# A change to a kernel

A Trainium2 kernel in raw Bass for eight cores. Each change is traced through the code before it is run; then its result is given, and at the end why.

## The inputs

From the reference program:

~~~python
kernel_name = 'mk_prb_d1_jaxref_2048_b0e0e7'
def setup_inputs(seed: int = 0):
    np.random.seed(seed)
    _w = jnp.asarray
    def _L0_attn_setup():
        import jax, jax.numpy as jnp
        import numpy as np
        key = jax.random.key(seed)
        k1, k2, k3, k4 = jax.random.split(key, 4)
        B, S, E, A = (4, 4096, 2048, 2048)
        scale = 1.0 / np.sqrt(E)
        return {'embedded': jax.random.normal(k1, (B, S, E), dtype=jnp.float32), 'Wk': jax.random.normal(k2, (A, E), dtype=jnp.float32) * scale, 'Wq': jax.random.normal(k3, (A, E), dtype=jnp.float32) * scale, 'Wv': jax.random.normal(k4, (A, E), dtype=jnp.float32) * scale}
    _L0_attn_in = _L0_attn_setup()
    def _L0_ffn_setup():
        import jax, jax.numpy as jnp
        import numpy as np
        LHS_BITS = 8
        RHS_BITS = 8
        def fake_quant(x, bits, axes):
            qmax = 2.0 ** (bits - 1) - 1.0
            amax = jnp.max(jnp.abs(x), axis=axes, keepdims=True)
            scale = jnp.where(amax > 0, amax / qmax, jnp.ones_like(amax))
            q = jnp.clip(jnp.round(x / scale), -qmax, qmax) * scale
            return x + jax.lax.stop_gradient(q - x)
        key = jax.random.key(seed)
        k1, k2, k3 = jax.random.split(key, 3)
        B, S, D, F = (4, 2048, 2048, 2048)
        x = jax.random.normal(k1, (B, S, D), dtype=jnp.float32)
        kernel = jax.random.normal(k2, (D, F), dtype=jnp.float32) * (1.0 / np.sqrt(D))
        bias = jax.random.normal(k3, (F,), dtype=jnp.float32) * 0.02
        return {'x': x, 'kernel': kernel, 'bias': bias}
    _L0_ffn_in = _L0_ffn_setup()
    _d = {
        "L0_attn_embedded": _L0_attn_in["embedded"],
        "L0_attn_Wk": _L0_attn_in["Wk"],
        "L0_attn_Wq": _L0_attn_in["Wq"],
        "L0_attn_Wv": _L0_attn_in["Wv"],
        "L0_ffn_kernel": _L0_ffn_in["kernel"],
        "L0_ffn_bias": _L0_ffn_in["bias"],
    }
    _x0 = _d["L0_attn_embedded"]
    _d["L0_attn_embedded"] = jax.random.normal(jax.random.fold_in(jax.random.key(seed), 1), (4, 4096, 2048), dtype=_x0.dtype)
    del _x0
    return _d
~~~

## The kernel

This version passes the check below. Parts that the changes do not touch are left out, as marked.

~~~python
import math
import numpy as np
from contextlib import ExitStack
import concourse.bass as bass
import concourse.mybir as mybir
from concourse.bass_utils import run_bass_kernel_spmd
F32 = mybir.dt.float32
BF16 = mybir.dt.bfloat16
AF = mybir.ActivationFunctionType
ALU = mybir.AluOpType
AX = mybir.AxisListType
S = 4096
E = 2048
NCH = E // 128
NT = S // 256
# ... lines 16 to 22 left out
POOL_W = CONST_W + 204 * KB
ORDER = [("D", 0), ("D", 1), ("F", 0), ("H", 0), ("F", 1), ("D", 2), ("H", 1), ("F", 2), ("D", 3), ("H", 2),
# ... lines 25 to 33 stand in the diff
    def __init__(self, pool_h, ps_h):
        self.f = pool_h.ap()
# ... lines 36 to 39 left out
        self.base = {"X": CONST_W, "Q": CONST_W + 64 * KB, "R": CONST_W + 128 * KB}
    def const(self, n):
        o = self.off
        self.off = o + (n + 3) // 4 * 4
        assert self.off <= CONST_W
        return self.f[:, o:o + n]
    def f32(self, region, kb, n):
        o = self.base[region] + kb * KB
        return self.f[:, o:o + n]
    def bf16(self, region, kb, n):
        o = 2 * (self.base[region] + kb * KB)
        return self.b[:, o:o + n]
    def bank(self, b, n=512):
        return self.ps[:, 512 * b:512 * b + n]
    def bankb(self, b, n=1024):
        return self.psb[:, 1024 * b:1024 * b + n]
def buffers(m):
    v = Names()
    v.identf = m.const(128)
    o = m.off
    m.const(64)
    v.identb = m.b[:, 2 * o:2 * o + 128]
    v.srow = m.const(NT)
    v.sy = m.const(NT)
    v.st6 = [m.const(24), m.const(24)]
    v.mv = [m.const(2), m.const(2)]
    v.small = [m.const(8), m.const(8)]
    v.ysmall = [m.const(4), m.const(4)]
# ... lines 68 to 84 stand in the diff
    v.nxb = m.bf16("R", 64, E)
# ... lines 86 to 94 stand in the diff
    v.y = [m.f32("R", 40 + 8 * k, E) for k in range(2)]
    v.nyb = [m.bf16("R", 56 + 4 * k, E) for k in range(2)]
    v.xo = [m.f32("X", 32 + 8 * k, E) for k in range(2)]
    v.xob = [m.bf16("X", 48 + 4 * k, E) for k in range(2)]
    v.xoT = m.bf16("X", 56, 2 * E)
    v.ring = [m.bf16("X", 16 * k, 4 * E) for k in range(4)]
    v.qo = [m.bf16("R", 16, 4 * E), m.bf16("R", 0, 4 * E)]
    v.xf = [m.f32("R", 32 + 8 * k, E) for k in range(4)]
    v.ny = [m.bf16("R", 64 + 4 * k, E) for k in range(2)]
    v.masks = m.f32("R", 72, 768)
    v.s = m.f32("Q", 0, 64 * KB).rearrange("p (b j k) -> p b j k", j=4, k=512)
    v.sb = m.bf16("Q", 0, 128 * KB).rearrange("p (b j k) -> p b j k", j=4, k=1024)
    v.tmp = [m.f32("Q", 56 + 2 * k, 512) for k in range(2)]
    return v
def semaphores(sem):
# ... lines 110 to 124 stand in the diff
    s.ring = [sem("ring%d_loaded" % k) for k in range(4)]
    s.ringw = [sem("ring%d_wv_loaded" % k) for k in range(4)]
    s.qp = [sem("qp%d_loaded" % k) for k in range(2)]
    s.xf = [sem("xin%d_loaded" % k) for k in range(4)]
    s.ny = [sem("nyin%d_loaded" % k) for k in range(2)]
    s.st = [sem("stage%d_stored" % k) for k in range(3)]
    s.xns = [sem("xn%d_stored" % k) for k in range(2)]
    s.nxs = sem("nxT_stored")
    s.xto = sem("xnT_own_stored")
# ... lines 134 to 137 left out
    s.pA = sem("pe_m_jobs")
    s.pB = sem("pe_q_jobs")
# ... lines 140 to 142 left out
    s.pF = sem("pe_pv_items")
    s.pH = sem("pe_out_jobs")
    s.ptr = sem("pe_transposed")
    s.pmx = sem("pe_max_transposed")
# ... lines 147 to 153 stand in the diff
    s.aon = sem("act_other_normalised")
    s.any = sem("act_ny_cast")
# ... lines 156 to 158 left out
    s.dch = sem("dve_chain")
    s.dbn = sem("dve_stats")
    s.dmv = sem("dve_variance")
    s.dxn = sem("dve_xn")
    s.dt = sem("dve_nx_scaled")
# ... lines 164 to 170 stand in the diff
    s.don = sem("dve_other_stats")
    s.dS = sem("dve_scores_copied")
    s.dneg = sem("dve_negmax")
# ... lines 174 to 179 stand in the diff
    return [(b, j) for b in range(2 * G + 2) for j in range(4) if b <= 2 * G or j >= 2]
def score_jobs_before(G):
# ... lines 182 to 196 left out
    n = sum(len(exps(g, i)) for g in range(G) for i in range(4))
    return n + sum(len(exps(G, i)) for i in range(j + 1))
# ... lines 199 to 204 stand in the diff
    items = []
    released = [None] * 4
    uses = {}
    def add(stage, G, part, done):
        r = len(items)
        z = (0, 1, 2, 0, 1, 3)[r] if r < 6 else (2, 0, 1, 3)[(r - 6) % 4]
        loaded = (s.ringw if stage == "H" else s.ring)[z]
        uses[(stage == "H", z)] = uses.get((stage == "H", z), 0) + 1
        items.append((stage, G, part, z, loaded, 32 * uses[(stage == "H", z)], released[z]))
        released[z] = done
    for stage, G in ORDER:
        if stage == "D":
            jobs = score_jobs(G)
            for b in range(2 * G + 2):
# ... lines 219 to 226 stand in the diff
    return items
def p_places(stage, G):
    if (stage, G) not in P_PLACES:
# ... lines 230 to 239 left out
    for stage, G in ORDER:
# ... lines 241 to 250 left out
def build_nc():
    nc = bass.Bass("TRN2", target_bir_lowering=False)
    d = Names()
    d.xo = nc.dram_tensor("xo", [NT, 128, E], F32, kind="ExternalInput").ap()
    d.xx = nc.dram_tensor("xx", [NT, 128, E], F32, kind="ExternalInput").ap()
    d.wq0 = nc.dram_tensor("wq0", [128, 16, 1024], F32, kind="ExternalInput").ap()
# ... lines 257 to 274 stand in the diff
        m = Mem(pool_h, ps_h)
        u = buffers(m)
        s = semaphores(lambda name: es.enter_context(nc.semaphore(name)))
# ... lines 278 to 293 left out
            def _(e):
                vector_program(e, m, u, s)
# ... lines 296 to 303 stand in the diff
    if released:
        q.wait_ge(released[0], released[1])
    if stage == "D":
        d3 = chunk3(dst, 512)
        q.dma_start(out=d3[:, :, 0:256], in_=d.xnTo[part]).then_inc(loaded, 16)
        q.dma_start(out=d3[:, :, 256:512], in_=d.xnTx[part]).then_inc(loaded, 16)
# ... lines 310 to 322 stand in the diff
        q.wait_ge(s.xto, 64 * (G + 1))
# ... lines 324 to 350 stand in the diff
    for n in range(4):
        load_nx(n)
    q.wait_ge(s.pB, 64)
# ... lines 354 to 364 left out
    q.wait_ge(s.aon, NT)
# ... lines 366 to 368 left out
    for r in range(3, len(items)):
        stage, G, part = items[r][0:3]
        if r == 5:
            q.wait_ge(s.xtx, 128)
            for k in range(2):
                q.wait_ge(s.xns[k], 256)
        if stage == "D" and part == 0 and G >= 2:
# ... lines 376 to 379 left out
    for j in range(4):
        q.wait_ge(s.dout, 60 + j + 1)
# ... lines 382 to 426 stand in the diff
    g.wait_ge(s.pB, 64)
    load_other(0)
    load_other(1)
    for n in range(NT):
# ... lines 431 to 437 left out
    def rows(t, z):
        return t[4 * (z // 4):4 * (z // 4) + 4, :, 512 * (z % 4):512 * (z % 4) + 512].rearrange("j p k -> p j k")
    def load_xf(t):
        g.dma_start(out=chunk3(u.xf[t % 4], 512), in_=rows(d.xo, t)).then_inc(s.xf[t % 4], 16)
    def load_ny(t):
        g.dma_start(out=chunk3(u.ny[t % 2], 512), in_=rows(d.nyS, t)).then_inc(s.ny[t % 2], 16)
    g.wait_ge(s.any, NT)
# ... lines 445 to 449 left out
    g.wait_ge(s.gadd, 4 * NT)
# ... lines 451 to 453 left out
    for t in range(15):
# ... lines 455 to 458 left out
        g.dma_start(out=rows(d.out, t), in_=chunk3(u.xf[t % 4], 512)).then_inc(s.out[t % 4], 16)
# ... lines 460 to 466 left out
def tensor_program(t, m, u, s):
    copied = [None] * 8
    def bank_free(b):
        if copied[b]:
            t.wait_ge(copied[b][0], copied[b][1])
    def transpose_tile(src, k):
        for h in range(2):
            bank_free(6 + h)
            for c in range(8):
                p = t.transpose(m.bankb(6 + h)[:, 128 * c:128 * c + 128],
# ... lines 477 to 515 stand in the diff
        if e == 0:
# ... lines 517 to 543 stand in the diff
        if f == 0:
            t.wait_ge(s.nxl[n % 4], 16 * (n // 4 + 1))
        for c in range(NCH):
            p = t.matmul(m.bank(b), u.nxl[n % 4][:, 128 * c:128 * c + 128],
                         u.nk[:, E * c + 512 * f:E * c + 512 * f + 512], start=c == 0, stop=c == NCH - 1)
        p.then_inc(s.pC, 1)
        copied[b] = (s.dC, i + 1)
# ... lines 551 to 553 left out
    t.wait_ge(s.aon, NT)
# ... lines 555 to 558 left out
    def ring_loaded():
        t.wait_ge(items[r][4], items[r][5])
        return u.ring[items[r][3]]
# ... lines 562 to 572 left out
    for stage, G in ORDER:
        places, Ge = p_places(stage, G)
        if stage == "D":
            for i, (b, j) in enumerate(score_jobs(G)):
# ... lines 577 to 583 left out
                for c in range(NCH):
                    lhs = u.qo[G % 2][:, 512 * c + 128 * j:512 * c + 128 * j + 128]
# ... lines 586 to 588 left out
                    else:
                        p = t.matmul(m.bank(bk), lhs, keys[:, c, :], start=c == 0, stop=c == NCH - 1)
                    if c == NCH - 1:
# ... lines 592 to 594 left out
                copied[bk] = (s.dS, score_jobs_before(G) + i + 1)
                if j == 3:
# ... lines 597 to 606 stand in the diff
                        rhs = u.sb[:, home(G, b), j0:4, 512 + 128 * k:512 + 128 * k + 128]
                        for e in range(4):
                            if b == 0 and k == 0:
                                bank_free(bk + e)
                            out = chunk3(m.bank(bk + e), 128)[:, j0:4, :]
# ... lines 612 to 618 stand in the diff
        else:
            for i in range(16):
                a, j = i // 4, i % 4
                bk = job_bank[(stage, G, i)]
                bank_free(bk)
# ... lines 624 to 635 left out
                copied[bk] = (s.dH, 16 * G + i + 1)
                if j == 3:
                    r += 1
def scalar_program(a, d, m, u, s):
# ... lines 640 to 669 stand in the diff
                a.wait_ge(s.xto, 16 * n)
# ... lines 671 to 688 stand in the diff
            a.wait_ge(s.xto, 16 * NT)
        if i >= 3:
            a.wait_ge(s.st[i % 3], 16 * (i // 3))
# ... lines 692 to 701 stand in the diff
        if n >= 2:
            a.wait_ge(s.nys[n % 2], 16 * (n // 2))
# ... lines 704 to 712 left out
    for n in range(NT):
        if n:
            cast_ny(n - 1)
        root(NT + n)
        a.wait_ge(s.don, n + 1)
        if n >= 2:
            a.wait_ge(s.ptr, 64 + 2 * (n - 1))
            a.wait_ge(s.xns[n % 2], 16 * (NT // 2 + n // 2))
# ... lines 721 to 727 stand in the diff
    other_transposed(NT - 1)
    job_bank, slab_bank = job_banks()
    for stage, G in ORDER:
        places, Ge = p_places(stage, G)
        for i in range(len(places)):
# ... lines 733 to 735 left out
            dst = u.sb[:, home(Ge, b), j, 512:1024]
            if half_block(Ge, j, b):
                a.activation(dst.rearrange("p (a t k) -> p a t k", a=2, t=2)[:, :, 0, :],
                             chunk3(m.bankb(6 + k % 2, 256), 128), AF.Copy).then_inc(s.aE, 1)
            else:
                a.activation(dst, m.bankb(6 + k % 2, 512), AF.Copy).then_inc(s.aE, 1)
# ... lines 742 to 750 left out
        elif stage == "F" and G:
            done = pv_items_before(G)
            for es in range(4):
                done += len(pv_items(G)) // 4
                a.wait_ge(s.pF, done)
                for e in range(4):
                    c = 4 * es + e
                    a.activation(u.qo[G % 2][:, 512 * c:512 * c + 512], m.bank(slab_bank[(G, es)] + e),
                                 AF.Copy).then_inc(s.aF, 1)
def vector_program(v, m, u, s):
    k = 0
    def stats(n, x, loaded, count):
        v.wait_ge(loaded, count)
        for q in range(4):
            p = v.bn_stats(u.st6[n % 2][:, 6 * q:6 * q + 6], x[:, 512 * q:512 * q + 512])
        p.then_inc(s.dbn, 1)
        v.wait_ge(s.dbn, n + 1)
        v.bn_aggr(u.mv[n % 2], u.st6[n % 2]).then_inc(s.dmv, 1)
    def amax_scales(k, am, am2, rec, r127, scale):
        v.scalar_tensor_tensor(am2, am, 0.0, am, op0=ALU.is_equal, op1=ALU.add).then_inc(s.dch, 1)
        v.wait_ge(s.dch, k + 1)
        v.reciprocal(rec, am2).then_inc(s.dch, 1)
        v.tensor_scalar(scale, am2, 1.0 / 127.0, None, op0=ALU.mult)
        v.wait_ge(s.dch, k + 2)
        v.tensor_scalar(r127, rec, 127.0, None, op0=ALU.mult).then_inc(s.dch, 1)
# ... lines 776 to 789 stand in the diff
        v.wait_ge(s.dch, k + 1)
        v.tensor_scalar(x, x, u.mv[n % 2][:, 0:1], rstd, op0=ALU.subtract, op1=ALU.mult).then_inc(s.dxn, 1)
        v.wait_ge(s.dxn, n + 1)
# ... lines 793 to 837 stand in the diff
    v.wait_ge(s.dch, k + 1)
    k = amax_scales(k + 1, am, am2, rec, r127, scale)
    v.tensor_scalar(u.bqb, u.bqb, r127, MAGIC, op0=ALU.mult, op1=ALU.add).then_inc(s.dch, 1)
# ... lines 841 to 847 stand in the diff
        for f in range(4):
# ... lines 849 to 851 left out
            v.scalar_tensor_tensor(y[:, 512 * f:512 * f + 512], m.bank((4 * n + f) % 6), u.srow[:, n:n + 1],
                                   u.scb[:, 512 * f:512 * f + 512], op0=ALU.mult, op1=ALU.mult).then_inc(s.dC, 1)
            if f == 0:
                stats(NT + n, u.xo[n % 2], s.xo[n % 2], 16 * (n // 2 + 1))
            if f == 1:
                sd, rstd, nmr = (u.small[n % 2][:, i:i + 1] for i in range(3))
                v.wait_ge(s.asd, NT + n + 1)
                v.reciprocal(rstd, sd).then_inc(s.dch, 1)
                v.wait_ge(s.dch, k + 1)
                v.tensor_scalar(nmr, u.mv[n % 2][:, 0:1], rstd, -1.0, op0=ALU.mult, op1=ALU.mult).then_inc(s.don, 1)
                k += 1
        v.wait_ge(s.gadd, 4 * n + 4)
        v.tensor_scalar(y, y, 0.0, 0.0, op0=ALU.max, op1=ALU.max, accum_out=am).then_inc(s.dch, 1)
        v.wait_ge(s.dch, k + 1)
        k = amax_scales(k + 1, am, am2, rec, ry, u.sy[:, n:n + 1])
        v.tensor_scalar(y, y, ry, MAGIC, op0=ALU.mult, op1=ALU.add).then_inc(s.dy, 1)
    job_bank, slab_bank = job_banks()
    v.wait_ge(s.masks, 16)
    for stage, G in ORDER:
        bm, neg, l, rsc = (z[G % 2] for z in (u.bm, u.neg, u.l, u.rsc))
        if stage == "D":
            jobs = score_jobs(G)
            first = score_jobs_before(G)
            for i, (b, j) in enumerate(jobs):
# ... lines 876 to 878 left out
                if b == 2 * G + j // 2:
                    w, o = (256, 0) if half_block(G, j, b) else (512, 256)
                    sd = u.s[:, home(G, b), j, 0:w]
                    v.tensor_add(sd, m.bank(bk, w), u.masks[:, o:o + w]).then_inc(s.dS, 1)
                    v.wait_ge(s.dS, first + i + 1)
                    v.reduce_max(acc, sd, axis=AX.X).then_inc(s.dch, 1)
# ... lines 885 to 888 left out
                if j == 3 and b >= 2 * G:
                    h = b - 2 * G
                    v.wait_ge(s.dS, first + i + 1)
                    v.wait_ge(s.dch, k)
                    v.tensor_reduce(neg[:, 2 * h:2 * h + 2], chunk3(bm, 8)[:, 2 * h:2 * h + 2, 0:b + 1], axis=AX.X,
                                    op=ALU.max, negate=True).then_inc(s.dch, 1)
                    v.wait_ge(s.dch, k + 1)
                    v.tensor_scalar(neg[:, 2 * h:2 * h + 2], neg[:, 2 * h:2 * h + 2], RSQ, None,
                                    op0=ALU.mult).then_inc(s.dneg, 1)
                    k += 1
        elif stage == "F":
            if G == 0:
                done = pv_items_before(G)
                for es in range(4):
                    done += len(pv_items(G)) // 4
                    v.wait_ge(s.pF, done)
                    for e in range(4):
                        c = 4 * es + e
                        v.tensor_copy(u.qo[G % 2][:, 512 * c:512 * c + 512],
                                      m.bank(slab_bank[(G, es)] + e)).then_inc(s.dF, 1)
        else:
            l2 = chunk3(l, 2)
            v.wait_ge(s.aexp, exps_until(G, 3))
            v.tensor_add(rsc, l2[:, :, 0], l2[:, :, 1]).then_inc(s.dch, 1)
            v.wait_ge(s.dch, k + 1)
            v.reciprocal(rsc, rsc).then_inc(s.dch, 1)
            v.wait_ge(s.dch, k + 2)
            v.tensor_scalar(rsc, rsc, 1.0e4, None, op0=ALU.mult).then_inc(s.dch, 1)
            k += 3
            for i in range(16):
# ... lines 919 to 924 left out
                v.scalar_tensor_tensor(xf, u.ny[z % 2][:, 512 * j:512 * j + 512], u.sy[:, 4 * G + j:4 * G + j + 1],
                                       xf, op0=ALU.mult, op1=ALU.add).then_inc(s.dch, 1)
                k += 1
                v.wait_ge(s.pH, h + 1)
                v.wait_ge(s.dch, k)
                v.tensor_scalar(u.tmp[h % 2], m.bank(job_bank[(stage, G, i)]), rsc[:, j:j + 1], MAGIC,
                                op0=ALU.mult, op1=ALU.add).then_inc(s.dH, 1)
                v.wait_ge(s.dH, h + 1)
                v.tensor_scalar(u.tmp[h % 2], u.tmp[h % 2], MAGIC, 1.0e-4,
                                op0=ALU.subtract, op1=ALU.mult).then_inc(s.dch, 1)
                v.wait_ge(s.dch, k + 1)
                v.tensor_add(xf, xf, u.tmp[h % 2]).then_inc(s.dout, 1)
                k += 1
def make_inputs(x, Wk, Wq, Wv, fk, fb):
    B = x.shape[0]
    wq0 = np.ascontiguousarray(Wq[:, :1024].reshape(16, 128, 1024).transpose(1, 0, 2))
# ... lines 941 to 947 stand in the diff
    zero = np.zeros((128, 128), dtype=np.float32)
    masks = []
    for par in (0, 1):
        last = zero if par else zero + np.float32(NEGBIG)
        masks.append(np.ascontiguousarray(np.concatenate([tri, last, zero, tri, zero, last], axis=1)))
    in_maps = []
    for core in range(2 * B):
# ... lines 955 to 964 left out
    for core in range(2 * B):
# ... lines 966 to 975 left out
        np.asarray(L0_attn_Wk, dtype=np.float32),
        np.asarray(L0_attn_Wq, dtype=np.float32),
        np.asarray(L0_attn_Wv, dtype=np.float32),
        np.asarray(L0_ffn_kernel, dtype=np.float32),
        np.asarray(L0_ffn_bias, dtype=np.float32))
# ... lines 981 to 985 left out
~~~

## The check

Each version is built for the chip and then run in the instruction-level simulator with its race detector on. The run must end, and the outputs must be finite and agree with the reference within bounds. A version can fail by a data race, a semaphore race, a deadlock, NaN or inf, wrong values, a read of memory that it has not written, or a refusal by the build. The simulator fills memory that was never written with NaN and refuses most reads of bytes that still belong to an earlier tile.

## Change 1, to the kernel above

~~~diff
--- before.py
+++ after.py
@@ -25,9 +25,12 @@
          ("F", 3), ("H", 3)]
 P_PLACES = {("D", 1): (0, range(4, 10), (8,)), ("H", 0): (1, range(1, 15), (8,)),
             ("H", 1): (2, range(4, 15), (5, 11)), ("H", 2): (3, range(5, 15), (4, 9, 14))}
-PIECES = [(0, 1), (1, 1), (2, 2), (4, 2), (6, 2), (8, 2), (10, 2), (12, 2), (14, 2)]
-XN_JOB = [24 + 38 * n // 15 for n in range(NT)]
+WK_PIECES = [(0, 2), (2, 2), (4, 4), (8, 4), (12, 4)]
+WQ_PIECES = [(0, 1), (1, 1), (2, 2), (4, 2), (6, 2), (8, 2), (10, 2), (12, 2), (14, 1), (15, 1)]
+A_JOBS = [(q, e) for q in range(4) for e in range(8)] + [(q, e) for e in range(8, 16) for q in range(4)]
+XN_JOB = [21 + 39 * n // 15 for n in range(NT)]
 B_BANKS = (0, 1, 2, 3, 6, 7)
+FK_BUF = (1, 2, 0, 3)
 class Names:
     pass
 class Mem:
@@ -68,17 +71,18 @@
     v.bsmall = m.const(8)
     v.eps = m.const(1)
     v.nmagic = m.const(1)
-    v.colmax = m.const(2)
-    v.colrec = m.const(2)
-    v.scales = [m.const(4), m.const(4)]
-    v.rcb = [m.const(256), m.const(256)]
+    v.colmax = m.const(1)
+    v.colrec = m.const(1)
+    v.colm2 = m.const(1)
+    v.cm = [m.const(128), m.const(128)]
+    v.ones = m.const(128)
     v.bm = [m.const(32), m.const(32)]
     v.neg = [m.const(4), m.const(4)]
     v.l = [m.const(8), m.const(8)]
     v.rsc = [m.const(4), m.const(4)]
-    v.wq0 = m.bf16("Q", 0, 16 * 1024)
-    v.wq = [m.bf16("Q", 32 + 4 * e, E) for e in range(8)]
-    v.wk = [m.bf16("R", 16 * k, 4 * E) for k in range(2)]
+    v.wk = [m.bf16("Q", 16 * k, 4 * E) for k in range(4)]
+    v.wq0 = m.bf16("R", 0, 16 * 1024)
+    v.wq = [m.bf16("X", 56, E), m.bf16("X", 60, E)] + [m.bf16("R", 16 + 4 * (k % 4), E) for k in range(6)]
     v.m = [m.bf16("X", 4 * e, E) for e in range(16)]
     v.x = [m.f32("R", 32 + 8 * k, E) for k in range(3)]
     v.xnb = [m.bf16("R", 56 + 4 * k, E) for k in range(2)]
@@ -86,9 +90,10 @@
     v.nxT = m.bf16("R", 68, E)
     v.xTs = m.bf16("R", 72, E)
     v.xnT = [m.bf16("R", 16 * k, 4 * E) for k in range(2)]
-    v.fk = [m.f32("R", 32 + 16 * k, 2 * E) for k in range(2)]
+    v.fk = [m.f32("R", 32 + 8 * k, E) for k in FK_BUF]
     v.scb = m.f32("R", 64, E)
     v.stage = [m.bf16("R", 72 + k, 512) for k in range(3)]
+    v.spread = m.f32("R", 75, 256)
     v.nk = m.bf16("Q", 0, 16 * E)
     v.bqb = m.f32("R", 32, E)
     v.nxl = [m.bf16("R", 4 * k, E) for k in range(4)]
@@ -110,15 +115,15 @@
     s = Names()
     s.ident = sem("ident_loaded")
     s.identb = sem("identb_loaded")
-    s.wq0 = [sem("wq_piece%d_loaded" % z) for z in range(len(PIECES))]
-    s.wk0 = [sem("wk_piece%d_loaded" % z) for z in range(len(PIECES))]
-    s.wq = [sem("wq%d_loaded" % e) for e in range(8)]
-    s.wk = [sem("wk%d_loaded" % k) for k in range(3)]
+    s.wq0 = [sem("wq_piece%d_loaded" % z) for z in range(len(WQ_PIECES))]
+    s.wk0 = [sem("wk_piece%d_loaded" % z) for z in range(len(WK_PIECES))]
+    s.wk1 = [sem("wk1_piece%d_loaded" % z) for z in range(4)]
+    s.wk = [sem("wk%d_loaded" % k) for k in (2, 3)]
+    s.wq = [sem("wq%d_loaded" % e) for e in range(8, 16)]
     s.x = [sem("x%d_loaded" % k) for k in range(3)]
     s.xnT = [sem("xnT%d_loaded" % k) for k in range(2)]
-    s.fk = [sem("fk%d_loaded" % k) for k in range(2)]
+    s.fk = [sem("fk%d_loaded" % k) for k in range(4)]
     s.bias = sem("bias_loaded")
-    s.rows = sem("rows_bounced")
     s.nxl = [sem("nx%d_loaded" % k) for k in range(4)]
     s.xo = [sem("xother%d_loaded" % k) for k in range(2)]
     s.masks = sem("masks_loaded")
@@ -147,7 +152,6 @@
     s.aM = sem("act_m_evicted")
     s.aQ = sem("act_q_evicted")
     s.asd = sem("act_root")
-    s.axn = sem("act_xn_cast")
     s.anx = sem("act_nx_cast")
     s.atr = sem("act_transposes_copied")
     s.ank = sem("act_nk_cast")
@@ -164,7 +168,7 @@
     s.dmx = sem("dve_fk_max")
     s.drd = sem("dve_max_reduced")
     s.dsc = sem("dve_scales")
-    s.drow = sem("dve_scale_rows")
+    s.dM = sem("dve_m_evicted")
     s.dfk = sem("dve_fk_scaled")
     s.dC = sem("dve_ffn_read")
     s.dy = sem("dve_y_scaled")
@@ -174,6 +178,7 @@
     s.dF = sem("dve_pv_copied")
     s.dH = sem("dve_out_read")
     s.dout = sem("dve_out_ready")
+    s.gxn = sem("pool_xn_cast")
     s.gadd = sem("pool_bias_added")
     return s
 def score_jobs(G):
@@ -199,6 +204,8 @@
 def pv_items(G):
     nb = 2 * G + 2
     return [(es, b, min(4, nb - b)) for es in range(4) for b in range(0, nb, 4)]
+def pv_per_item(G):
+    return 2 if G == 0 else 1
 def pv_items_before(G):
     return sum(len(pv_items(g)) for g in range(G))
 def ring_items(s):
@@ -219,8 +226,10 @@
                 done = 1 + max(i for i, job in enumerate(jobs) if job[0] == b)
                 add("D", G, b, (s.pD, score_jobs_before(G) + done))
         elif stage == "F":
-            for i, part in enumerate(pv_items(G)):
-                add("F", G, part, (s.pF, pv_items_before(G) + i + 1))
+            n = pv_per_item(G)
+            parts = pv_items(G)
+            for i in range(0, len(parts), n):
+                add("F", G, parts[i], (s.pF, pv_items_before(G) + i + n))
         else:
             for a in range(4):
                 add("H", G, a, (s.pH, 16 * G + 4 * a + 4))
@@ -257,18 +266,17 @@
     d.wq1 = nc.dram_tensor("wq1", [8, 128, 16, 128], F32, kind="ExternalInput").ap()
     d.wk = nc.dram_tensor("wk", [4, 128, 16, 512], F32, kind="ExternalInput").ap()
     d.wv = nc.dram_tensor("wv", [4, 128, 16, 512], F32, kind="ExternalInput").ap()
-    d.fker = nc.dram_tensor("fker", [8, 128, 16, 256], F32, kind="ExternalInput").ap()
+    d.fker = nc.dram_tensor("fker", [16, 128, 16, 128], F32, kind="ExternalInput").ap()
     d.fbias = nc.dram_tensor("fbias", [1, E], F32, kind="ExternalInput").ap()
     d.masks = nc.dram_tensor("masks", [128, 768], F32, kind="ExternalInput").ap()
     d.ident = nc.dram_tensor("ident", [128, 128], F32, kind="ExternalInput").ap()
     d.out = nc.dram_tensor("out", [NT, 128, E], F32, kind="ExternalOutput").ap()
-    d.xnS = nc.dram_tensor("xnS", [S, E], BF16, kind="Internal").ap()
+    d.xnS = nc.dram_tensor("xnS", [4, 128, S // 128, 512], BF16, kind="Internal").ap()
     d.xnTo = nc.dram_tensor("xnTo", [8, 128, 16, 256], BF16, kind="Internal").ap()
     d.xnTx = nc.dram_tensor("xnTx", [8, 128, 16, 256], BF16, kind="Internal").ap()
     d.qpS = nc.dram_tensor("qpS", [4, 128, 16, 512], BF16, kind="Internal").ap()
     d.nxS = nc.dram_tensor("nxS", [NT, 128, E], BF16, kind="Internal").ap()
     d.nyS = nc.dram_tensor("nyS", [NT, 128, E], BF16, kind="Internal").ap()
-    d.rowS = nc.dram_tensor("rowS", [8, 4, 128], F32, kind="Internal").ap()
     with ExitStack() as es:
         pool_h = es.enter_context(nc.sbuf_tensor("pool", [128, POOL_W], F32))
         ps_h = es.enter_context(nc.psum_tensor("pspool", [128, 4096], F32))
@@ -296,8 +304,6 @@
     return nc
 def chunk3(ap, k):
     return ap.rearrange("p (c k) -> p c k", k=k)
-def chunk3(ap, k):
-    return ap.rearrange("p (c k) -> p c k", k=k)
 def ring_load(q, d, u, item):
     stage, G, part, z, loaded, _, released = item
     dst = u.ring[z]
@@ -310,13 +316,16 @@
     elif stage == "F":
         es, b, nb = part
         for h in range(2):
-            rows = d.xnS[512 * b + 256 * nb * h:512 * b + 256 * nb * (h + 1), 512 * es:512 * es + 512]
-            q.dma_start(out=chunk3(dst[:, 1024 * nb * h:1024 * nb * (h + 1)], 512),
-                        in_=rows.rearrange("(k p) e -> p k e", p=128)).then_inc(loaded, 16)
+            n = 2 * nb * pv_per_item(G)
+            slab, k = (es + h, 4 * b) if G == 0 else (es, 4 * b + n * h)
+            q.dma_start(out=chunk3(dst[:, 512 * n * h:512 * n * (h + 1)], 512),
+                        in_=d.xnS[slab, :, k:k + n, :]).then_inc(loaded, 16)
     else:
         for h in range(2):
             q.dma_start(out=chunk3(dst[:, 4096 * h:4096 * h + 4096], 512),
                         in_=d.wv[part, :, 8 * h:8 * h + 8, :]).then_inc(loaded, 16)
+def store_xn(q, d, s, src, k, kt):
+    q.dma_start(out=d.xnS[:, :, kt, :].rearrange("s p k -> p s k"), in_=chunk3(src, 512)).then_inc(s.xns[k % 2], 16)
 def sync_program(q, d, u, s):
     q.dma_start(out=u.identf, in_=d.ident).then_inc(s.ident, 16)
     def load_xnT(G):
@@ -324,27 +333,32 @@
         for b in (2 * G, 2 * G + 1):
             q.dma_start(out=chunk3(u.xnT[G % 2], 512)[:, :, 256 * (b % 2):256 * (b % 2) + 256],
                         in_=d.xnTo[b]).then_inc(s.xnT[G % 2], 16)
-    def bounce_scales(z):
-        q.wait_ge(s.drow, z + 1)
-        q.dma_start(out=d.rowS[z], in_=u.rcb[z % 2][0:4, 0:128]).then_inc(s.rows, 16)
-        q.wait_ge(s.rows, 48 * z + 16)
-        for h, dst in ((0, u.scb[:, 256 * z:256 * z + 256]), (2, u.rcb[z % 2])):
-            q.dma_start(out=dst, in_=d.rowS[z:z + 1, h:h + 2, :].rearrange("o h p -> o (h p)").partition_broadcast(128)
-                        ).then_inc(s.rows, 16)
+    def load_x(n):
+        if n >= 3:
+            q.wait_ge(s.anx, n - 2)
+        q.dma_start(out=u.x[n % 3], in_=d.xo[n]).then_inc(s.x[n % 3], 16)
     def load_nx(n):
         q.dma_start(out=u.nxl[n % 4], in_=d.nxS[n]).then_inc(s.nxl[n % 4], 16)
     def load_qp(G):
         q.dma_start(out=u.qo[G % 2], in_=d.qpS[G].rearrange("p c k -> p (c k)")).then_inc(s.qp[G % 2], 16)
-    q.wait_ge(s.pA, 48)
-    load_xnT(0)
+    q.wait_ge(s.wk[0], 16)
+    load_x(0)
+    load_x(1)
+    q.wait_ge(s.wk[1], 16)
+    load_x(2)
+    for n in range(NT):
+        if 3 <= n + 2 < NT:
+            load_x(n + 2)
+        q.wait_ge(s.gxn, n + 1)
+        store_xn(q, d, s, u.xnb[n % 2], n, 4 * (n // 2) + n % 2)
+        if n == 10:
+            q.wait_ge(s.pA, 48)
+            load_xnT(0)
     q.wait_ge(s.pA, 64)
     load_xnT(1)
-    for z in range(8):
-        bounce_scales(z)
-        if z in (1, 4):
-            G = 2 if z == 1 else 3
-            q.wait_ge(s.pB, 16 * (G - 1))
-            load_xnT(G)
+    for G in (2, 3):
+        q.wait_ge(s.pB, 16 * (G - 1))
+        load_xnT(G)
     items = ring_items(s)
     q.wait_ge(s.pB, 48)
     q.wait_ge(s.nxs, 16 * NT)
@@ -382,45 +396,76 @@
         q.dma_start(out=d.out[NT - 4 + j, :, 1536:2048], in_=u.xf[3][:, 512 * j:512 * j + 512]).then_inc(s.outl, 16)
     q.wait_ge(s.outl, 64)
 def gpsimd_program(g, d, u, s):
-    def load_wq(e):
-        g.dma_start(out=chunk3(u.wq[e], 128), in_=d.wq1[e]).then_inc(s.wq[e], 16)
-    def load_wk(q):
-        g.dma_start(out=chunk3(u.wk[q % 2], 512), in_=d.wk[q]).then_inc(s.wk[q - 1], 16)
-    def load_x(n):
-        if n >= 3:
-            g.wait_ge(s.anx, n - 2)
-        g.dma_start(out=u.x[n % 3], in_=d.xo[n]).then_inc(s.x[n % 3], 16)
-    for z, (c, n) in enumerate(PIECES):
+    def load_wk0(z):
+        c, n = WK_PIECES[z]
         g.dma_start(out=chunk3(u.wk[0][:, 512 * c:512 * (c + n)], 512), in_=d.wk[0, :, c:c + n, :]
                     ).then_inc(s.wk0[z], 16)
+    def load_wq0(z):
+        c, n = WQ_PIECES[z]
         g.dma_start(out=chunk3(u.wq0[:, 1024 * c:1024 * (c + n)], 1024), in_=d.wq0[:, c:c + n, :]
                     ).then_inc(s.wq0[z], 16)
-    for e in range(8):
+    def load_wq(e):
+        g.dma_start(out=chunk3(u.wq[e - 8], 128), in_=d.wq1[e - 8]).then_inc(s.wq[e - 8], 16)
+    def cast_xn(n):
+        g.wait_ge(s.dxn, n + 1)
+        if n >= 2:
+            g.wait_ge(s.ptr, 4 * (n - 2) + 2)
+            g.wait_ge(s.xns[n % 2], 16 * (n // 2))
+        g.tensor_copy(u.xnb[n % 2], u.x[n % 3]).then_inc(s.gxn, 1)
+    load_wk0(0)
+    load_wq0(0)
+    load_wq0(1)
+    load_wk0(1)
+    load_wq0(2)
+    load_wk0(2)
+    load_wq0(3)
+    load_wq0(4)
+    load_wk0(3)
+    load_wq0(5)
+    load_wq0(6)
+    load_wk0(4)
+    load_wq0(7)
+    load_wq0(8)
+    load_wq0(9)
+    for z in range(4):
+        g.dma_start(out=chunk3(u.wk[1][:, 2048 * z:2048 * z + 2048], 512), in_=d.wk[1, :, 4 * z:4 * z + 4, :]
+                    ).then_inc(s.wk1[z], 16)
+    for k in (2, 3):
+        g.dma_start(out=chunk3(u.wk[k], 512), in_=d.wk[k]).then_inc(s.wk[k - 2], 16)
+    load_wq(8)
+    load_wq(9)
+    g.dma_start(out=u.identb, in_=d.ident).then_inc(s.identb, 16)
+    for n in range(5):
+        cast_xn(n)
+    g.wait_ge(s.pA, 32)
+    for e in range(10, 14):
         load_wq(e)
-    load_wk(1)
-    for n in range(3):
-        load_x(n)
-    g.dma_start(out=u.identb, in_=d.ident).then_inc(s.identb, 16)
-    g.wait_ge(s.pA, 16)
-    load_wk(2)
-    for n in range(3, 6):
-        load_x(n)
-    g.wait_ge(s.pA, 32)
-    load_wk(3)
-    for n in range(6, NT):
-        load_x(n)
+    for n in range(5, 10):
+        cast_xn(n)
+    g.wait_ge(s.pA, 44)
+    load_wq(14)
+    cast_xn(10)
+    g.wait_ge(s.pA, 48)
+    load_wq(15)
     def load_fk(z):
-        g.dma_start(out=chunk3(u.fk[z % 2], 256), in_=d.fker[z]).then_inc(s.fk[z % 2], 16)
-    g.wait_ge(s.anx, NT)
+        g.dma_start(out=chunk3(u.fk[z % 4], 128), in_=d.fker[z]).then_inc(s.fk[z % 4], 16)
+    for n in range(11, 15):
+        cast_xn(n)
+    g.wait_ge(s.anx, 14)
     load_fk(0)
-    g.wait_ge(s.ptr, 4 * NT)
+    cast_xn(15)
+    g.wait_ge(s.anx, 15)
+    load_fk(1)
+    g.wait_ge(s.anx, 16)
+    load_fk(2)
+    g.wait_ge(s.ptr, 4 * NT - 2)
     for k in range(2):
         g.wait_ge(s.xns[k], 128)
-    load_fk(1)
-    for z in range(2, 8):
-        g.wait_ge(s.ank, z - 1)
+    load_fk(3)
+    for z in range(4, 16):
+        g.wait_ge(s.ank, z - 3)
         load_fk(z)
-    g.wait_ge(s.ank, 7)
+    g.wait_ge(s.ank, 15)
     g.dma_start(out=u.bqb, in_=d.fbias.partition_broadcast(128)).then_inc(s.bias, 16)
     def load_other(n):
         g.dma_start(out=u.xo[n % 2], in_=d.xx[n]).then_inc(s.xo[n % 2], 16)
@@ -477,39 +522,52 @@
                                 src[:, 1024 * h + 128 * c:1024 * h + 128 * c + 128], u.identb)
             p.then_inc(s.ptr, 1)
             copied[6 + h] = (s.atr, k + h + 1)
-    for z, (c0, n) in enumerate(PIECES):
-        t.wait_ge(s.wk0[z], 16)
-        t.wait_ge(s.wq0[z], 16)
-        for c in range(c0, c0 + n):
+    def m_evicted(i):
+        if i < 16:
+            return (s.dM if i % 2 else s.aM, i // 2 + 1)
+        return (s.aM, i - 7)
+    for q in range(2):
+        for c in range(NCH):
+            if q == 0:
+                for z, (c0, n) in enumerate(WK_PIECES):
+                    if c == c0:
+                        t.wait_ge(s.wk0[z], 16)
+                for z, (c0, n) in enumerate(WQ_PIECES):
+                    if c == c0:
+                        t.wait_ge(s.wq0[z], 16)
+            elif c % 4 == 0:
+                t.wait_ge(s.wk1[c // 4], 16)
             for e in range(8):
+                if c == 0:
+                    bank_free(e)
                 p = t.matmul(m.bank(e), u.wq0[:, 1024 * c + 128 * e:1024 * c + 128 * e + 128],
-                             u.wk[0][:, 512 * c:512 * c + 512], start=c == 0, stop=c == NCH - 1)
+                             u.wk[q][:, 512 * c:512 * c + 512], start=c == 0, stop=c == NCH - 1)
                 if c == NCH - 1:
                     p.then_inc(s.pA, 1)
-                    copied[e] = (s.aM, e + 1)
-    for i in range(8, 64):
-        q, e, b = i // 16, i % 16, i % 6
+                    copied[e] = m_evicted(8 * q + e)
+    for i in range(16, 64):
+        (q, e), b = A_JOBS[i], i % 6
         bank_free(b)
-        if q == 0:
+        if i in (16, 24):
+            t.wait_ge(s.wk[q - 2], 16)
+        if e >= 8 and q == 0:
             t.wait_ge(s.wq[e - 8], 16)
-        elif e == 0:
-            t.wait_ge(s.wk[q - 1], 16)
         for c in range(NCH):
             lhs = u.wq0[:, 1024 * c + 128 * e:1024 * c + 128 * e + 128] if e < 8 else \
                 u.wq[e - 8][:, 128 * c:128 * c + 128]
-            p = t.matmul(m.bank(b), lhs, u.wk[q % 2][:, 512 * c:512 * c + 512], start=c == 0, stop=c == NCH - 1)
+            p = t.matmul(m.bank(b), lhs, u.wk[q][:, 512 * c:512 * c + 512], start=c == 0, stop=c == NCH - 1)
         p.then_inc(s.pA, 1)
-        copied[b] = (s.aM, i + 1)
+        copied[b] = m_evicted(i)
+        if i - 2 in XN_JOB:
+            n = XN_JOB.index(i - 2)
+            t.wait_ge(s.anx, n + 1)
+            transpose_tile(u.nxb, 4 * n + 2)
         if i in XN_JOB:
             n = XN_JOB.index(i)
             if n == 0:
                 t.wait_ge(s.identb, 16)
-            t.wait_ge(s.axn, n + 1)
+            t.wait_ge(s.gxn, n + 1)
             transpose_tile(u.xnb[n % 2], 4 * n)
-        if i - 1 in XN_JOB:
-            n = XN_JOB.index(i - 1)
-            t.wait_ge(s.anx, n + 1)
-            transpose_tile(u.nxb, 4 * n + 2)
     for i in range(64):
         G, e, b = i // 16, i % 16, B_BANKS[i % 6]
         bank_free(b)
@@ -517,27 +575,28 @@
             t.wait_ge(s.xnT[G % 2], 32 * (G // 2 + 1))
         for c in range(NCH):
             if i == 0 and c == NCH - 1:
-                t.wait_ge(s.aM, 64)
+                t.wait_ge(s.aM, 56)
+                t.wait_ge(s.dM, 8)
             p = t.matmul(m.bank(b), u.m[c][:, 128 * e:128 * e + 128], u.xnT[G % 2][:, 512 * c:512 * c + 512],
                          start=c == 0, stop=c == NCH - 1)
         p.then_inc(s.pB, 1)
         copied[b] = (s.aQ, i + 1)
-        if i % 6 == 1 and 7 <= i <= 49:
-            z = i // 6 - 1
+        if i % 3 == 2 and i <= 47:
+            z = i // 3
             if z == 0:
                 t.wait_ge(s.ident, 16)
             t.wait_ge(s.dmx, z + 1)
             bank_free(4 + z % 2)
+            t.transpose(m.bank(4 + z % 2, 128), u.cm[z % 2], u.identf).then_inc(s.pmx, 1)
+        if i % 3 == 1 and 4 <= i <= 49:
+            z = (i - 4) // 3
+            t.wait_ge(s.dsc, z + 1)
             for h in range(2):
-                p = t.transpose(m.bank(4 + z % 2)[:, 128 * h:128 * h + 128],
-                                u.scb[:, 256 * z + 128 * h:256 * z + 128 * h + 128], u.identf)
+                p = t.transpose(m.bank(4 + z % 2)[:, 128 + 128 * h:256 + 128 * h], u.spread[:, 128 * h:128 * h + 128],
+                                u.identf)
             p.then_inc(s.pmx, 1)
-        if i % 6 == 2 and 8 <= i <= 50:
-            z = i // 6 - 1
-            t.wait_ge(s.dsc, z + 1)
-            t.transpose(m.bank(4 + z % 2)[0:4, 256:384], u.scales[z % 2], u.identf).then_inc(s.pmx, 1)
-            copied[4 + z % 2] = (s.drow, z + 1)
-    t.wait_ge(s.ank, 8)
+            copied[4 + z % 2] = (s.dfk, z + 1)
+    t.wait_ge(s.ank, 16)
     for i in range(64):
         n, f, b = i // 4, i % 4, i % 6
         bank_free(b)
@@ -597,10 +656,10 @@
                     r += 1
         elif stage == "F":
             t.wait_ge(s.aE, p_groups_before(G + 1))
-            for es, b0, nb in pv_items(G):
+            for i, (es, b0, nb) in enumerate(pv_items(G)):
                 last = b0 + nb == 2 * G + 2
                 bk = slab_bank[(G, es)]
-                xn = chunk3(ring_loaded(), 512)
+                xn = chunk3(ring_loaded(), 512)[:, 8 * (es % 2) if G == 0 else 0:16, :]
                 for b in range(b0, b0 + nb):
                     for k in range(4):
                         j0 = 0 if b < 2 * G else 2 * (b - 2 * G) + k % 2
@@ -612,7 +671,7 @@
                             p = t.matmul(out, xn[:, 4 * (b - b0) + k, 128 * e:128 * e + 128], rhs,
                                          start=b == 0 and k == 0, stop=last and b == b0 + nb - 1 and k == 3)
                 p.then_inc(s.pF, 1)
-                r += 1
+                r += (i + 1) % pv_per_item(G) == 0
                 if last:
                     for e in range(4):
                         copied[bk + e] = pv_copied(s, G, 4 * es + e)
@@ -640,30 +699,28 @@
     def root(n):
         a.wait_ge(s.dmv, n + 1)
         a.activation(u.small[n % 2][:, 0:1], u.mv[n % 2][:, 1:2], AF.Sqrt, bias=1e-5).then_inc(s.asd, 1)
-    def store_xn(src, k, kt):
-        a.dma_start(out=d.xnS[128 * kt:128 * kt + 128, :], in_=src).then_inc(s.xns[k % 2], 16)
     def copy_transposed(dst, k):
         for h in range(2):
             a.wait_ge(s.ptr, k + h + 1)
             a.activation(dst[:, 8 * h:8 * h + 8, :], chunk3(m.bankb(6 + h), 128), AF.Copy).then_inc(s.atr, 1)
         a.wait_ge(s.atr, k + 2)
-    def cast_xn(n):
-        a.wait_ge(s.dxn, n + 1)
-        if n >= 2:
-            a.wait_ge(s.ptr, 4 * (n - 2) + 2)
-            a.wait_ge(s.xns[n % 2], 16 * (n // 2))
-        a.activation(u.xnb[n % 2], u.x[n % 3], AF.Copy).then_inc(s.axn, 1)
-        a.wait_ge(s.axn, n + 1)
-        store_xn(u.xnb[n % 2], n, 4 * (n // 2) + n % 2)
     def cast_nx(n):
         a.wait_ge(s.dt, n + 1)
         if n:
             a.wait_ge(s.ptr, 4 * n)
         a.activation(u.nxb, u.x[n % 3], AF.Copy, bias=-MAGIC).then_inc(s.anx, 1)
     for i in range(64):
-        a.wait_ge(s.pA, i + 1)
-        a.activation(u.m[i % 16][:, 512 * (i // 16):512 * (i // 16) + 512], m.bank(i if i < 8 else i % 6),
-                     AF.Copy).then_inc(s.aM, 1)
+        if i >= 16 or i % 2 == 0:
+            q, e = A_JOBS[i]
+            a.wait_ge(s.pA, i + 1)
+            a.activation(u.m[e][:, 512 * q:512 * q + 512], m.bank(i % 8 if i < 16 else i % 6), AF.Copy
+                         ).then_inc(s.aM, 1)
+        if i - 2 in XN_JOB:
+            n = XN_JOB.index(i - 2)
+            if n:
+                a.wait_ge(s.nxs, 16 * n)
+            copy_transposed(chunk3(u.nxT, 128), 4 * n + 2)
+            a.dma_start(out=d.nxS[n], in_=u.nxT).then_inc(s.nxs, 16)
         if i in XN_JOB:
             n = XN_JOB.index(i)
             if n:
@@ -671,18 +728,9 @@
             copy_transposed(chunk3(u.xTs, 128), 4 * n)
             a.dma_start(out=d.xnTo[n // 2, :, :, 128 * (n % 2):128 * (n % 2) + 128],
                         in_=chunk3(u.xTs, 128)).then_inc(s.xto, 16)
-        if i - 1 in XN_JOB:
-            n = XN_JOB.index(i - 1)
-            if n:
-                a.wait_ge(s.nxs, 16 * n)
-            copy_transposed(chunk3(u.nxT, 128), 4 * n + 2)
-            a.dma_start(out=d.nxS[n], in_=u.nxT).then_inc(s.nxs, 16)
+            cast_nx(n)
         if i + 3 in XN_JOB:
             root(XN_JOB.index(i + 3))
-        if i + 2 in XN_JOB:
-            cast_xn(XN_JOB.index(i + 2))
-        if i + 1 in XN_JOB:
-            cast_nx(XN_JOB.index(i + 1))
     for i in range(64):
         a.wait_ge(s.pB, i + 1)
         if i == 0:
@@ -692,10 +740,10 @@
         a.activation(u.stage[i % 3], m.bank(B_BANKS[i % 6]), AF.Copy).then_inc(s.aQ, 1)
         a.wait_ge(s.aQ, i + 1)
         a.dma_start(out=d.qpS[i // 16, :, i % 16, :], in_=u.stage[i % 3]).then_inc(s.st[i % 3], 16)
-        if i % 6 == 2 and 14 <= i <= 56:
-            z = (i - 14) // 6
+        if i % 3 == 2 and 8 <= i <= 53:
+            z = (i - 8) // 3
             a.wait_ge(s.dfk, z + 1)
-            a.activation(chunk3(u.nk, E)[:, :, 256 * z:256 * z + 256], chunk3(u.fk[z % 2], 256), AF.Copy,
+            a.activation(chunk3(u.nk, E)[:, :, 128 * z:128 * z + 128], chunk3(u.fk[z % 4], 128), AF.Copy,
                          bias=-MAGIC).then_inc(s.ank, 1)
     def cast_ny(n):
         a.wait_ge(s.dy, n + 1)
@@ -721,7 +769,7 @@
         a.activation(u.xob[n % 2], u.xo[n % 2], AF.Identity, scale=u.small[n % 2][:, 1:2],
                      bias=u.small[n % 2][:, 2:3]).then_inc(s.aon, 1)
         a.wait_ge(s.aon, n + 1)
-        store_xn(u.xob[n % 2], n, 4 * (n // 2) + 2 + n % 2)
+        store_xn(a, d, s, u.xob[n % 2], n, 4 * (n // 2) + 2 + n % 2)
         if n:
             other_transposed(n - 1)
     cast_ny(NT - 1)
@@ -776,14 +824,17 @@
         v.wait_ge(s.dch, k + 3)
         return k + 3
     v.memset(u.eps, 1e-5)
+    v.memset(u.ones, 1.0)
     v.memset(u.nmagic, -MAGIC)
     v.memset(u.l[0], 0.0)
     v.memset(u.l[1], 0.0)
-    stats(0, u.x[0], s.x[0], 16)
+    for i in range(1, 16, 2):
+        q, e = A_JOBS[i]
+        v.wait_ge(s.pA, i + 1)
+        v.tensor_copy(u.m[e][:, 512 * q:512 * q + 512], m.bank(i % 8)).then_inc(s.dM, 1)
     for n in range(NT):
-        if n + 1 < NT:
-            stats(n + 1, u.x[(n + 1) % 3], s.x[(n + 1) % 3], 16 * ((n + 1) // 3 + 1))
         x = u.x[n % 3]
+        stats(n, x, s.x[n % 3], 16 * (n // 3 + 1))
         sd, rstd, am, am2, rec, r127 = (u.small[n % 2][:, i:i + 1] for i in (0, 1, 3, 4, 5, 6))
         v.wait_ge(s.asd, n + 1)
         v.reciprocal(rstd, sd).then_inc(s.dch, 1)
@@ -793,45 +844,45 @@
         v.reduce_max(am, x, axis=AX.X, apply_absolute_value=True).then_inc(s.dch, 1)
         v.wait_ge(s.dch, k + 2)
         k = amax_scales(k + 2, am, am2, rec, r127, u.srow[:, n:n + 1])
-        v.wait_ge(s.axn, n + 1)
+        v.wait_ge(s.gxn, n + 1)
         v.tensor_scalar(x, x, r127, MAGIC, op0=ALU.mult, op1=ALU.add).then_inc(s.dt, 1)
     def slab_max(z):
-        if z == 0:
-            v.wait_ge(s.ptr, 4 * NT)
-            v.wait_ge(s.nxs, 16 * NT)
-        v.wait_ge(s.fk[z % 2], 16 * (z // 2 + 1))
-        v.tensor_reduce(u.scb[:, 256 * z:256 * z + 256], u.fk[z % 2].rearrange("p (c f) -> p f c", c=16), axis=AX.X,
+        v.wait_ge(s.fk[z % 4], 16 * (z // 4 + 1))
+        if z >= 2:
+            v.wait_ge(s.pmx, 2 * z - 3)
+        v.tensor_reduce(u.cm[z % 2], u.fk[z % 4].rearrange("p (c f) -> p f c", c=16), axis=AX.X,
                         op=ALU.max, apply_absolute_value=True).then_inc(s.dmx, 1)
     def slab_scales(z, k):
-        sc = u.scales[z % 2]
         v.wait_ge(s.pmx, 2 * z + 1)
-        v.tensor_reduce(u.colmax, chunk3(m.bank(4 + z % 2, 256), 128), axis=AX.X, op=ALU.max).then_inc(s.drd, 1)
+        v.reduce_max(u.colmax, m.bank(4 + z % 2, 128), axis=AX.X).then_inc(s.drd, 1)
         v.wait_ge(s.drd, z + 1)
-        v.scalar_tensor_tensor(u.colmax, u.colmax, 0.0, u.colmax, op0=ALU.is_equal, op1=ALU.add).then_inc(s.dch, 1)
+        if z == 0:
+            v.wait_ge(s.xto, 16 * NT)
+        v.scalar_tensor_tensor(u.colm2, u.colmax, 0.0, u.colmax, op0=ALU.is_equal, op1=ALU.add).then_inc(s.dch, 1)
         v.wait_ge(s.dch, k + 1)
-        v.reciprocal(u.colrec, u.colmax).then_inc(s.dch, 1)
-        v.tensor_scalar(sc[:, 0:2], u.colmax, 1.0 / 127.0, None, op0=ALU.mult)
+        v.reciprocal(u.colrec, u.colm2).then_inc(s.dch, 1)
+        v.tensor_scalar(u.spread[:, 128:256], u.ones, u.colm2, 1.0 / 127.0, op0=ALU.mult, op1=ALU.mult)
         v.wait_ge(s.dch, k + 2)
-        v.tensor_scalar(sc[:, 2:4], u.colrec, 127.0, None, op0=ALU.mult).then_inc(s.dsc, 1)
-        v.wait_ge(s.pmx, 2 * z + 2)
-        v.tensor_copy(u.rcb[z % 2][0:4, 0:128], m.bank(4 + z % 2)[0:4, 256:384]).then_inc(s.drow, 1)
+        v.tensor_scalar(u.spread[:, 0:128], u.ones, u.colrec, 127.0, op0=ALU.mult, op1=ALU.mult).then_inc(s.dsc, 1)
         return k + 2
     def slab_quant(z, k):
-        x = chunk3(u.fk[z % 2], 256)
-        v.wait_ge(s.rows, 48 * (z + 1))
-        v.tensor_tensor(x, x, u.rcb[z % 2].rearrange("p (o f) -> p o f", o=1).broadcast_to([128, 16, 256]),
-                        op=ALU.mult).then_inc(s.dch, 1)
+        x = chunk3(u.fk[z % 4], 128)
+        v.wait_ge(s.pmx, 2 * z + 2)
+        if z == 0:
+            v.wait_ge(s.nxs, 16 * NT)
+        v.tensor_copy(u.scb[:, 128 * z:128 * z + 128], m.bank(4 + z % 2)[:, 256:384])
+        v.tensor_tensor(x, x, m.bank(4 + z % 2)[:, 128:256].rearrange("p (o f) -> p o f", o=1).broadcast_to(
+            [128, 16, 128]), op=ALU.mult).then_inc(s.dch, 1)
         v.wait_ge(s.dch, k + 1)
         v.tensor_scalar(x, x, MAGIC, None, op0=ALU.add).then_inc(s.dfk, 1)
         return k + 1
     slab_max(0)
-    k = slab_scales(0, k)
-    for z in range(8):
-        if z + 1 < 8:
-            slab_max(z + 1)
+    slab_max(1)
+    for z in range(16):
+        k = slab_scales(z, k)
+        if z + 2 < 16:
+            slab_max(z + 2)
         k = slab_quant(z, k)
-        if z + 1 < 8:
-            k = slab_scales(z + 1, k)
     am, am2, rec, r127, scale = (u.bsmall[:, i:i + 1] for i in range(5))
     v.wait_ge(s.bias, 16)
     v.reduce_max(am, u.bqb, axis=AX.X, apply_absolute_value=True).then_inc(s.dch, 1)
@@ -841,7 +892,7 @@
     v.wait_ge(s.dch, k + 1)
     v.tensor_scalar(u.bqb, u.bqb, MAGIC, scale, op0=ALU.subtract, op1=ALU.mult).then_inc(s.dch, 1)
     k += 2
-    v.wait_ge(s.ank, 8)
+    v.wait_ge(s.ank, 16)
     for n in range(NT):
         y = u.y[n % 2]
         am, am2, rec, ry = (u.ysmall[n % 2][:, i:i + 1] for i in range(4))
@@ -941,7 +992,7 @@
     wq1 = np.ascontiguousarray(Wq[:, 1024:].reshape(16, 128, 8, 128).transpose(2, 1, 0, 3))
     wk = np.ascontiguousarray(Wk.reshape(16, 128, 4, 512).transpose(2, 1, 0, 3))
     wv = np.ascontiguousarray(Wv.T.reshape(16, 128, 4, 512).transpose(2, 1, 0, 3))
-    fk = np.ascontiguousarray(fk.reshape(16, 128, 8, 256).transpose(2, 1, 0, 3))
+    fk = np.ascontiguousarray(fk.reshape(16, 128, 16, 128).transpose(2, 1, 0, 3))
     fb = np.ascontiguousarray(fb.reshape(1, E))
     ident = np.eye(128, dtype=np.float32)
     tri = np.where(np.arange(128)[None, :] <= np.arange(128)[:, None], 0.0, NEGBIG).astype(np.float32)
~~~

### Trace

1. Hunks in order.
 - Tables: `WK_PIECES`, `WQ_PIECES`, a new job order `A_JOBS`, new `XN_JOB`, `FK_BUF`.
 - Buffers: all four `wk` in Q 0-64; `wq0` in R 0-32; `wq` in X 56-64 and R 16-32; `fk` as four 8 KB slots; `cm`, `ones`, `colm2`, `spread`; `scales`, `rcb` dropped.
 - Semaphores: `wk1`, `dM`, `gxn` added, `fk` widened; `axn`, `rows`, `drow` dropped.
 - Ring: two F items for G=0 instead of four; `xnS` re-laid as [4,128,32,512]; `rowS` dropped.
 - Sync: now loads x and stores xn. Pool: casts xn. PE: phase A order, slab transposes in banks 4 and 5. ACT: half of the first 16 evictions, casts of nx moved. DVE: odd evictions, 16 slabs of 128.
 - Host: `fker` as 16 slabs.

2. Space. Constants dropped: 4+4+8+512 = 528 words (rounded to 4); added: 4+4+4+256+128 = 396. The area shrinks. R ends at `spread`, 75+1 = 76 KB, and Q at 64, so 64+64+76 = 204 KB agrees with `POOL_W`.

3. Phase A, jobs 0-15. Pieces cover c = 0..15 (2+2+4+4+4; 1+1+2·6+1+1), and Pool issues all 5 and 10. For q=1 `bank_free(e)` waits `m_evicted(e)`: e=0 gives aM 1, e=1 gives dM 1, e=7 gives dM 4. ACT takes even jobs and DVE odd ones from `m.bank(i % 8)`. Job 16 on bank 4 waits job 12's aM 7. Totals: aM 8+48 = 56, dM 8, which are the values waited in B.

4. Could `wq` overwrite live `wq0`? `wq[2..5]` lie on R 16-32, which is `wq0` for c = 8..15. The first 32 entries of `A_JOBS` are all of e<8, and Pool has `g.wait_ge(s.pA, 32)` before `load_wq(10..13)`. wq14 reuses R 16 after pA 44 (e=10 is jobs 40-43), and wq15 reuses R 20 after pA 48 (e=11 is 44-47). `xnT[0]` on R 0-16 loads after pA 48, `xnT[1]` after pA 64. `m[14]` and `m[15]` on X 56-64 are first written after jobs 56 and 60, while wq8 and wq9 are last read at job 39.

5. B's job 0 reads `m[c]` for c<15 before the aM 56 wait, and the new order writes `m[14]` q=0 only at job 56. Is this unordered? Job 62 uses bank 2 and waits job 56: aM 49, which is exactly that eviction. B's first `bank_free(0)` waits job 60. Odd m[1..7] of q=0 were waited through dM 1..4. `m[15]` follows the explicit wait.

6. Transposes in A. `XN_JOB` = 21,23,26,28,31,34,36,39,41,44,47,49,52,54,57,60. The smallest gap is 2, and the nx tile is done at job+2, so at i=23 both fall together: PE and ACT both take nx(0) (k=2) before xn(1) (k=4). ptr and atr counts therefore stay in step, and the last, nx(15), is at 62.

7. Is there a cycle among root, Pool cast and x load?
 - First trips: root(0) at ACT i=18 needs stats(0), which follows eight DVE copies (pA 16). root(1) at i=20 needs DVE trip 0, hence gxn 1; cast_xn(0) waits only dxn 1. root(3) at i=25 needs x3, loaded after anx 1 (ACT i=21), and gxn 3, whose cast waits ptr 2 (PE job 21) and store 0 on sync.
 - Middle: cast_xn(4) precedes Pool's pA 32; it needs asd 5 (ACT i=28) and ptr 10 (job 26). PE finishes job 31 and then waits gxn 5. gxn 6 is needed first by root(6) at i=33, beyond pA 32. cast_xn(9) precedes pA 44 and serves job 44; cast_xn(10) needs root(10) at i=44.
 - Sync at n=10 waits pA 48. Store 10 is already issued, and x12 too. cast_xn(13) needs store 11, and x13 is needed at i=51. PE completes job 47 without them.
 - Last: root(15) at i=57 needs x15 (anx 13) and gxn 15. No ring of waits appears.

8. The removed `axn` waits: DVE now has `v.wait_ge(s.gxn, n + 1)` before overwriting x; PE waits gxn before `xnb`; sync waits it before `store_xn`. The Pool cast waits ptr 4(n-2)+2 and xns for its slot. It is an SBUF-to-SBUF copy, legal for an engine without PSUM access. Sync's DMAs keep one dtype, and the casting loads stay on Pool, as the Trainium skill requires of DMAs that cast (DMA page).

9. fk slots. z=0 on R 40 is x[1], last n=13: anx 14. z=1 on R 48 is n=14: anx 15. z=2 on R 32: anx 16. z=3 on R 56-64 covers both xnb: ptr 62 (xn 15) and xns 128 each. Slot z waits `ank z-3`, the cast of z-4. The bias on R 32 waits ank 15, so z=14 is cast.

10. Slab loop. PE order is i=2 cm0, 4 spread0, 5 cm1, 7 spread1, up to 47 and 49, so pmx reads 2z+1 and 2z+2. `slab_max(z)` waits 2z-3, the transpose of cm z-2. Bank 4+z%2 is reused after dfk z+1, behind both DVE reads of the bank that follow the spread transposes. Does ACT starve it? ACT casts z at i=3z+8, after spread z at PE i=3z+4; max(z+2) needs ank z-1, ACT i=3z+2, which depends on quant(z-2), earlier on DVE. PE may lead ACT by six banks, so for z=11: ACT i=41, PE spread at 37. The last cast is i=53, giving ank 16.

11. DVE chaining and overlays. `colm2`, `colrec` and x each have a dch wait before their reader. `spread` (R 75, inside xTs) is first written after xto 256; `scb` (nxb and nxT) after nxs 256, which follows the last nx transposes. spread z+1 is written after pmx 2z+2. The PSUM page allows one PSUM tensor input per VectorE instruction: the multiply has x in SBUF and one bank operand. Algebra: spread[f,j] transposed gives the value of f in every row; columns 128-256 hold 127/max, 256-384 max/127, matching their two uses.

12. Ring. For G=0 the parts are es 0 and 2; h loads slab es+h, tiles 0-8, into 4096 elements each. The reader slices `8 * (es % 2)` and advances r on odd i, releasing at pF+2. For G≥1, tiles 4b+2nb·h match the old row formula, and the tile number 4(n//2)+n%2 (+2 for others) is unchanged. Slots shift for H0 to 1,3,2,0, each freed by `released[z]`, an earlier item. r==5 is still D1's last item. The Pool lines that load H items are left out.

13. xns is incremented by sync, then ACT. Could they mix? ACT's first later store follows ank 16, which depends on fk 3, loaded after xns 128. The counts are ordered.

14. Weighing. No fault was found. The riskiest access is PE's early read of `m[14]` in B, closed by job 62's `bank_free` on aM 49; next is `spread` over xTs, closed by `v.wait_ge(s.xto, 16 * NT)`. What remains is the unseen item handling and the length of the wait chain. The forecast is a pass.

Verdict before the run: it passes the check (chance of passing: 85 in 100).

### Result

The version passed the check. It also gave the right result on a Trainium2 chip.

## Why change 1 passed

A near version failed with a data race:

~~~text
PsumBankConflict: PSUM bank conflict (core 0): Activation READ(pspool) and the earlier DVE READ(pspool) both use PSUM bank 4, partitions 0-31, and nothing orders them: the earlier instruction is DVE instruction #230 and engine Activation is only synchronized with DVE instructions through #228.
Prior Instruction I-10897 : DVE TensorTensor out=[dt.float32@pool_set+43984:[[53200, 128], [1, 2048]]] in=[dt.float32@pool_set+43984:[[53200, 128], [1, 2048]], dt.float32@pspool_set+2176:[[4096, 128], [0, 16], [1, 128]]] op=AluOpType.mult  update:S[dve_chain]++1
[cut]
~~~

From that version to this one:

~~~diff
--- before.py
+++ after.py
@@ -153,5 +153,4 @@
     s.aQ = sem("act_q_evicted")
     s.asd = sem("act_root")
-    s.asc = sem("act_scales_copied")
     s.anx = sem("act_nx_cast")
     s.atr = sem("act_transposes_copied")
@@ -589,6 +588,4 @@
             t.wait_ge(s.dmx, z + 1)
             bank_free(4 + z % 2)
-            if z >= 2:
-                t.wait_ge(s.asc, z - 1)
             t.transpose(m.bank(4 + z % 2, 128), u.cm[z % 2], u.identf).then_inc(s.pmx, 1)
         if i % 3 == 1 and 4 <= i <= 49:
@@ -744,10 +741,4 @@
         a.wait_ge(s.aQ, i + 1)
         a.dma_start(out=d.qpS[i // 16, :, i % 16, :], in_=u.stage[i % 3]).then_inc(s.st[i % 3], 16)
-        if i % 3 == 2 and 5 <= i <= 50:
-            z = (i - 5) // 3
-            a.wait_ge(s.pmx, 2 * z + 2)
-            if z == 0:
-                a.wait_ge(s.nxs, 16 * NT)
-            a.activation(u.scb[:, 128 * z:128 * z + 128], m.bank(4 + z % 2)[:, 256:384], AF.Copy).then_inc(s.asc, 1)
         if i % 3 == 2 and 8 <= i <= 53:
             z = (i - 8) // 3
@@ -878,4 +869,7 @@
         x = chunk3(u.fk[z % 4], 128)
         v.wait_ge(s.pmx, 2 * z + 2)
+        if z == 0:
+            v.wait_ge(s.nxs, 16 * NT)
+        v.tensor_copy(u.scb[:, 128 * z:128 * z + 128], m.bank(4 + z % 2)[:, 256:384])
         v.tensor_tensor(x, x, m.bank(4 + z % 2)[:, 128:256].rearrange("p (o f) -> p o f", o=1).broadcast_to(
             [128, 16, 128]), op=ALU.mult).then_inc(s.dch, 1)
~~~

The place most easily broken is the slab's scale bank. `t.transpose(m.bank(4 + z % 2)[:, 128 + 128 * h:256 + 128 * h], ...)` puts both scale rows in one PSUM bank, and each must be read out: columns 128 to 256 for the multiply, 256 to 384 for `scb`. Here DVE does both, beginning with `v.tensor_copy(u.scb[:, 128 * z:128 * z + 128], m.bank(4 + z % 2)[:, 256:384])`, so no second engine reads the bank. PE reuses it only after `copied[4 + z % 2] = (s.dfk, z + 1)`, which DVE increments after both reads.

The near version gave the second read to ACT, behind `a.wait_ge(s.pmx, 2 * z + 2)`. DVE waited for the same count, so nothing ordered the two reads.

The message names a DVE TensorTensor reading `pspool_set+2176`: 4·512 + 128, so bank 4, column 128. Its SBUF operand, 43984, is `fk` slot 0, so z is a multiple of 4. Counting DVE's instructions without the waits, #230 is the multiply of z = 0 and #228 is the `spread` write that pmx 2 follows. The ACT instruction is not printed, but the `scb` copy is ACT's only read of bank 4 in this phase, since its evictions there use `B_BANKS`.

The rule stands in the message and on the PSUM page: two engines may not use one bank and quadrant at once, even when both read disjoint columns. That page measured such read pairs raising errors on trn2; no chip run of the near version is shown here.

The trace in hindsight. The forecast was right. Step 10 decided it: bank 4+z%2 is reused "after dfk z+1, behind both DVE reads of the bank". That puts both readers on one engine, although the step does not name the ban on two engines reading one bank. Step 11 adds the single PSUM operand of the multiply and the waits that free `spread` and `scb`.



Recounted and matching: 528 and 396 words, aM 56, dM 8, the sixteen XN_JOB values, job 62 on aM 49, the pmx counts 2z+1 and 2z+2, and H0's slots 1, 3, 2, 0.

The result settles step 7's wait chain and the Pool ring loads that step 12 marks as left out.

To carry over. When one PSUM bank holds two results, check which engine reads each: a shared wait on the producer does not order two readers, and disjoint columns do not separate them. Put both reads on one engine or order them with a semaphore.
